# A change to a kernel

A Trainium2 kernel in raw Bass. Each change is traced through the code before it is run; then its result is given, and at the end why.

## The inputs

From the reference program:

~~~python
kernel_name = 'mk_gnn_preln_d4_gnn_r32_2ffb07'
~~~

The reference program's inputs, by name, type and shape:

~~~text
x: float32 [3125, 64]
src: int32 [103125]
dst: int32 [103125]
edge_type_16: int32 [103125]
edge_type_8: int32 [103125]
edge_weight1: float32 [103125, 1]
node_type_4: int32 [3125]
L0_gnn_weight: float32 [8, 64, 64]
L0_gnn_h_bias: float32 [64]
L0_gnn_loop_weight: float32 [64, 64]
L1_gnn_weight: float32 [16, 64, 64]
L2_gnn_weight1: float32 [64, 64]
L2_gnn_weight2: float32 [64, 64]
L3_gnn_Wk: float32 [4, 64, 64]
L3_gnn_Wq: float32 [4, 64, 64]
L3_gnn_Wv: float32 [4, 64, 64]
L3_gnn_Wa: float32 [4, 64, 64]
L3_gnn_rel_att: float32 [4, 8, 16, 16]
L3_gnn_rel_msg: float32 [4, 8, 16, 16]
L3_gnn_rel_pri: float32 [4, 8]
~~~

## The kernel

This version passes the check below. Parts that the changes do not touch are left out, as marked.

~~~python
from contextlib import ExitStack
import concourse.bass as bass
from concourse import mybir
P = 128
F32 = mybir.dt.float32
F16 = mybir.dt.float16
BF16 = mybir.dt.bfloat16
I32 = mybir.dt.int32
ALU = mybir.AluOpType
ACT = mybir.ActivationFunctionType
AX_X = mybir.AxisListType.X
N = 3125
E = 103125
D = 64
NW = -(-N // P)
NP = NW * P
NB = NW + 1
EC = -(-E // P)
CB = -(-NB // 7) * 7
LASTP = E - (P - 1) * EC
LASTN = N - (NW - 1) * P
T = 832
assert T >= EC + NW and T % 32 == 0 and EC // 32 * 32 < EC < EC // 32 * 32 + 32 and EC % 32 < 16
REC = 4
RB = 31
assert EC % (2 * RB) == 0
G = 16
MAXLOC = float(P)
FLAG = 2.0 ** 100
COLS = 2 * T
AW = 68
WPB = 7
ACC0 = 4
BANK = 512
SCRATCH = 17 * T
ACC_BANKS = -(-NW // WPB)
SW = -(-NW // 2)
AC = SW * P
DW = D + 1
WIDE = 8
WB = 4
PARTS = ((0, 7), (7, 13), (13, 19), (19, 25))
HALVES = ((0, 2 * WPB), (2 * WPB, NW))
RING = 64
TAIL = EC % 16
R0, R1, R3 = 8, 16, 8
NT = 4
H, HS = 4, 16
EPS = 1e-5
FAR = 1.0e30
def acc_at(w):
    return (w // WPB) * BANK + ACC0 + (w % WPB) * AW
class Steps:
    def __init__(self, engine, sem):
        self.engine, self.sem, self.done, self.at, self.per = engine, sem, 0, None, 0
    def after(self, instruction):
        self.then(instruction)
        self.wait()
    def then(self, instruction):
        instruction.then_inc(self.sem, 1)
        self.done += 1
    def wait(self, but=0):
        now = self.done - but if self.at is None else self.at * self.per + (self.done - but)
        self.engine.wait_ge(self.sem, now)
    def enter(self, index, per, first=0):
        self.at, self.per, self.entered = index, per, self.done
        self.done -= first * per
    def leave(self, turns, first=0):
        assert self.done + first * self.per - self.entered == self.per, (self.done, self.entered, self.per)
        self.at, self.done = None, self.entered + self.per * turns
class Group:
    def __init__(self, turn, half):
        self.turn, self.half, self.n = turn, half, turn * 2 + half
    def next(self):
        return Group(self.turn + self.half, 1 - self.half)
    def prev(self):
        return Group(self.turn - (1 - self.half), 1 - self.half)
    def second(self):
        return isinstance(self.n, int) and self.n == 1
def gnn_kernel(nc, x, src, dst, edge_type_16, edge_type_8, edge_weight1, node_type_4, w0, bias0,
               loop0, w1, w2a, w2b, wk, wq, wv, wa, rel_att, rel_msg, rel_pri, out):
    table0 = nc.dram_tensor("table0", [NP * R0, D], F32, kind="Internal").ap()
    table1 = nc.dram_tensor("table1", [NP * R1, D], F32, kind="Internal").ap()
    counts = nc.dram_tensor("counts", [2 * NW, P, AC], F32, kind="Internal").ap()
    table3 = nc.dram_tensor("table3", [NP * R3, 2 * D], F32, kind="Internal").ap()
    records = nc.dram_tensor("records", [T * P, REC], I32, kind="Internal").ap()
    resorted = nc.dram_tensor("resorted", [EC * P, REC], I32, kind="Internal").ap()
    squares = [nc.dram_tensor(f"square{i}", [P, P], F32, kind="Internal").ap() for i in range(2)]
    locals_t = nc.dram_tensor("locals_t", [T, P], BF16, kind="Internal").ap()
    sizes = nc.dram_tensor("sizes", [P, 1], F32, kind="Internal").ap()
    split_sums = nc.dram_tensor("split_sums", [NP + COLS, AW], F32, kind="Internal").ap()
    with ExitStack() as ctx:
        def sb(name, shape, dt=F32):
            return ctx.enter_context(nc.sbuf_tensor(name, shape, dt))
        def sem(name):
            return ctx.enter_context(nc.semaphore(name))
        acc = ctx.enter_context(nc.psum_tensor("acc", [P, ACC_BANKS * BANK], F32))
        work = ctx.enter_context(nc.psum_tensor("work", [P, 4 * BANK], F32))
        def bank(i):
            return work[:, i * BANK:(i + 1) * BANK]
        ident = sb("ident", [P, P])
        identb = sb("identb", [P, P], BF16)
        before = sb("before", [P, P])
# ... lines 104 to 133 left out
        def cut(n, dt=F32):
            a = scratch[:, spos[0]:spos[0] + n]
            spos[0] += n
            assert spos[0] <= SCRATCH
            return a.bitcast(dt) if dt != F32 else a
# ... lines 139 to 281 left out
        L = [Layer(n) for n in range(4)]
# ... lines 283 to 286 left out
        s_prod, s_own, s_ownT = sem("s_prod"), sem("s_own"), sem("s_ownT")
        s_gap, s_exp, s_exT, s_ex = sem("s_gap"), sem("s_exp"), sem("s_exT"), sem("s_ex")
        s_mask, s_inner, s_msg = sem("s_mask"), sem("s_inner"), sem("s_msg")
        s_sum, s_split = sem("s_sum"), sem("s_split")
        s_heads, s_runp, s_run, s_factor = sem("s_heads"), sem("s_runp"), sem("s_run"), sem("s_factor")
        s_ended, s_endp, s_endT = sem("s_ended"), sem("s_endp"), sem("s_endT")
        s_cleared, s_scattered, s_again = sem("s_cleared"), sem("s_scattered"), sem("s_again")
        HALF_T = T // 2
        ENDS = 3 * BANK + HALF_T
        W3 = 8 + 3 * H
        CHUNKS = QUADS = -(-NP // BANK)
        CHUNK = COLS // P
        RUNS = NP // P * AW
        TURNS = T // (2 * G)
# ... lines 301 to 313 left out
        def load_rows(sp, g):
            sp.dma_start(recs[:, bass.ds(g.n * G, G), :], records[bass.ds(g.n * (G * P), G * P), :].rearrange("(j p) r -> p j r", p=P)).then_inc(s_rows[g.half], 16)
        def store_table(sp, lay, table, width):
            rows = table.rearrange("(w p r) d -> w p (r d)", p=P, r=width // table.shape[1])
            for w in range(NW):
                sp.wait_ge(lay.taken[w % 2], w // 2 + 1)
                sp.dma_start(rows[w], piece(w, width)).then_inc(lay.stored[w % 4], 16)
                if lay is L[0] and w == 16:
                    sp.wait_ge(s_sorted, 1)
                    for h in range(2):
                        load_rows(sp, Group(0, h))
        def piece(w, width):
            if width == R0 * D:
                return evac[w % 2][:, w // 2 % 2 * width:(w // 2 % 2 + 1) * width]
            return (evac[0][:, :], evac[1][:, :], cs[:, :, :].rearrange("p w d -> p (w d)")[:, 0:width], scratch[:, SCRATCH - width:SCRATCH])[w % 4]
        def wait_stored(engine, lay):
            for i in range(4):
                engine.wait_ge(lay.stored[i], 16 * ((NW + 3 - i) // 4))
        def spread_sp(sp):
            for i in range(2):
                sp.wait_ge(s_located[i], 16 * ((T // G // 4 + 1 - i) // 2))
            sp.wait_ge(s_hm, CHUNKS)
            sp.dma_start(spread, locals_t[0:G, :].rearrange("g e -> (g e)").partition_broadcast(P)).then_inc(s_spread, 16)
            with sp.Fori(1, T // G) as n:
                sp.wait_ge(s_hotT, n)
                sp.sem_inc(sp_held, 1)
                sp.dma_start(spread, locals_t[bass.ds(n * G, G), :].rearrange("g e -> (g e)").partition_broadcast(P)).then_inc(s_spread, 16)
        def finish(sp):
            for g in range(NW // 8):
                sp.wait_ge(s_outx, g + 1)
                sp.dma_start(out[8 * g * P:8 * (g + 1) * P, :].rearrange("(w p) d -> p w d", p=P), xs[:, 8 * g:8 * g + 8, :]).then_inc(s_out, 16)
            sp.wait_ge(s_outx, NW // 8 + 1)
            sp.dma_start(out[(NW - 1) * P:N, :], xs[0:LASTN, NW - 1, :]).then_inc(s_out, 16)
            sp.wait_ge(s_out, 16 * (NW // 8 + 1))
        def load_group(sp, g):
            _, starts = nc.values_load_multi_w_load_instructions(
                start_i[0:1, bass.ds(g.n * G, G)], engines=[sp.engine], min_val=0, max_val=(T - 1) * P,
                skip_runtime_bounds_check_because="starts are sums of counts of edges")
            for k in range(G):
                sp.dma_start(item_recs[:, g.half * G + k, :], records[bass.ds(starts[k], P), :]).then_inc(s_recs[g.half], 16)
        def load_edges(sp, a, to, n, ahead):
            for rows in (slice(0, 7 * 16), slice(7 * 16, P - 1)):
                sp.dma_start(to[rows, :], a[rows.start * n + ahead:rows.stop * n + ahead].rearrange("(p c) -> p c", c=n)).then_inc(s_edges, 16)
            sp.dma_start(to[P - 1:P, 0:LASTP - ahead], a[(P - 1) * n + ahead:E].rearrange("(p c) -> p c", p=1)).then_inc(s_edges, 16)
        def late_weights(sp):
            sp.wait_ge(s_clear, 2)
# ... lines 360 to 374 left out
        def types(sp):
            sp.dma_start(types_i[:, 0:N], node_type_4.partition_broadcast(P)).then_inc(s_types, 16)
        def clear_sums(sp):
            for c in range(0, RUNS, 2 * P):
                n = min(2 * P, RUNS - c)
                sp.dma_start(split_sums[0:NP, :].rearrange("(p r) c -> p (r c)", p=P)[:, c:c + n], zeros[:, 0:2 * n].bitcast(F32)).then_inc(s_cleared, 16)
# ... lines 381 to 418 left out
        def counts_act(act, k):
# ... lines 420 to 423 left out
            for w in range(NW):
                to = keep[w % 2]
                _, (end,) = nc.values_load_multi_w_load_instructions(
                    ends[0:1, w:w + 1], engines=[act.engine], min_val=WIDE, max_val=T + WIDE,
                    skip_runtime_bounds_check_because="ends are counts of tiles, and WIDE")
                if w >= 2 or k > 0:
                    act.wait_ge(s_kept[w % 2], 16 * (w // 2 + k * ((NW + 1 - w % 2) // 2)))
# ... lines 431 to 438 left out
        def degrees_act(act, k, w):
            n_win = (SW, NW - SW)[k]
            for j in range(n_win):
                last = nc.scalar.activation(junk[:, :], keep[w % 2][:, j * P:(j + 1) * P], ACT.Copy, accum_out=degp[:, k * SW + j, w:w + 1])
                last.then_inc(s_degrees, 1)
                act.wait_ge(s_degrees, k * SW * NW + w * n_win + j + 1)
# ... lines 445 to 472 left out
        def quad_blocks(g):
            return range(max(0, 4 * g - 4), min(4 * g, T // G // 4))
        def flags_act(act, b):
            act.wait_ge(s_fourp, b + 1)
            if b >= 2:
                act.wait_ge(s_marked, b - 1)
                act.wait_ge(s_located[b % 2], 16 * (b // 2))
            nc.scalar.activation(evac[b % 2][0:D, 0:BANK // 2].bitcast(BF16), bank(2 + b % 2)[0:D, :], ACT.Copy, scale=FLAG).then_inc(s_fourT, 1)
            act.wait_ge(s_fourT, b + 1)
            act.dma_start(locals_t[b * 4 * G:(b + 1) * 4 * G, :].rearrange("(n j) e -> j n e", j=G),
                          evac[b % 2][0:D:H, 0:BANK // 2].bitcast(BF16).rearrange("q (n e) -> q n e", e=P)).then_inc(s_located[b % 2], 16)
# ... lines 484 to 498 left out
        def gather_group(pool, lay, table, q, many):
            for j in range(many):
                at = (q * G + j) * DW
                pool.indirect_dma_start(ring[:, at:at + D], None, table,
                                        bass.IndirectOffsetOnAxis(stage_row[q % 2][:, j:j + 1], 0)).then_inc(lay.gathered[q % 2], 16)
        def turn_pe(pe, turned, turned_sb, n_rows, source):
            for w in range(NW):
                if w % 4 == 0 and w >= 8:
                    pe.wait_ge(turned_sb, w // 4 - 1)
                if w == HALVES[1][0]:
                    pe.wait_ge(L[0].norm, 2)
                last = nc.tensor.transpose(bank((w // 4) % 2)[0:n_rows, (w % 4) * P:(w % 4 + 1) * P], source(w), ident[:, :])
                if w % 4 == 3 or w == NW - 1:
                    last.then_inc(turned, 1)
        def node_pe(pe, k):
# ... lines 514 to 533 left out
            pe.wait_ge(s_sizes, 1)
            nc.tensor.matmul(sizes_at(0, 1), falls[:, :], ones[:, 0:1], start=False, stop=False, skip_group_check=True).then_inc(s_tiles, 1)
            for w in range(NW):
                pe.wait_ge(lay.turned_sb, w // 4 + 1)
# ... lines 538 to 541 left out
                if w == NW - 1:
                    pe.wait_ge(s_sizes, 2)
                    nc.tensor.matmul(sizes_at(1, NB), totals[:, 0:NB], ones[:, 0:1], start=False, stop=False, skip_group_check=True).then_inc(s_tiles, 1)
                if w >= 2:
                    pe.wait_ge(lay.taken[w % 2], w // 2)
# ... lines 547 to 549 left out
                last.then_inc(lay.made, 1)
                last = nc.tensor.matmul(acc[:, acc_at(w):acc_at(w) + D], lhsT, loop_sb[:, :], start=False, stop=False, skip_group_check=True)
            last.then_inc(lay.summed, 1)
        def sizes_at(i, rows):
            b = ACC_BANKS - 1 if i == 0 else 0
            return acc[0:rows, b * BANK + ACC0 + WPB * AW + i:b * BANK + ACC0 + WPB * AW + i + 1]
        def clear_acc():
            for b in range(ACC_BANKS):
                nc.tensor.matmul(acc[:, b * BANK:(b + 1) * BANK], identb[:, :], zeros[:, :], start=True, stop=False, skip_group_check=True)
        def turn_pairs_pe(pe, lay):
            for p in range(SW):
                n = min(2, NW - 2 * p) * D
                if p % 4 == 0 and p >= 8:
                    pe.wait_ge(lay.turned_sb, p // 4 - 1)
                if p == HALVES[1][0] // 2:
                    pe.wait_ge(lay.norm, 2)
                last = nc.tensor.transpose(bank((p // 4) % 2)[0:n, (p % 4) * P:(p % 4 + 1) * P], hs[:, 2 * p:min(2 * p + 2, NW), :].rearrange("p w d -> p (w d)"), ident[:, :])
                if p % 4 == 3 or p == SW - 1:
                    last.then_inc(lay.turned, 1)
        def made(p, i):
            both = (work, acc)[p % 2]
            return both[:, i * 2 * BANK:(i + 1) * 2 * BANK]
# ... lines 572 to 587 left out
        def edge_pe(pe, k):
# ... lines 589 to 596 left out
            for b in range(4):
                last = nc.tensor.matmul(bank(b), identb[:, :], zeros[:, :], start=True, stop=False, skip_group_check=True)
            last.then_inc(lay.tile, WIDE)
            with pe.Fori(0, TURNS) as it:
                for h in range(2):
# ... lines 602 to 605 left out
                    for j in range(G):
# ... lines 607 to 611 left out
                        for s in range(n_win):
                            last = nc.tensor.matmul(bank(s // 4)[:, s % 4 * P:(s % 4 + 1) * P], wide[(h * G + j) % WIDE][:, s * P:(s + 1) * P], hotb[h][:, j, :],
                                                    start=False, stop=False, skip_group_check=True)
                        last.then_inc(lay.tile, 1)
                    _, slots = nc.values_load_multi_w_load_instructions(
# ... lines 617 to 620 left out
                    for j in range(G):
                        last = nc.tensor.matmul(acc[:, bass.ds(offs_[j], DW)], hot[h][:, j, :], ring[:, bass.ds(slots[j], DW)],
                                                start=False, stop=False, skip_group_check=True)
                    last.then_inc(lay.summed, 1)
            stop_acc(lay)
        def stop_acc(lay):
            for b in range(ACC_BANKS):
                last = nc.tensor.matmul(acc[:, b * BANK:b * BANK + 1], identb[:, :], zeros[:, 0:1], start=False, stop=True, skip_group_check=True)
            last.then_inc(lay.done, 1)
        flat_recs = recs[:, :, :].rearrange("p t r -> p (t r)").bitcast(F32)
# ... lines 631 to 633 left out
        def dense_pe(pe):
# ... lines 635 to 637 left out
            for m in range(4 * QUADS):
                g, i = m // 4, m % 4
                many = min(4, NW - 4 * g)
                pe.wait_ge(s_block[i], 16 * (g * 4 + many))
                if i == 0 and g >= 2:
                    pe.wait_ge(s_catT, g - 1)
                if m == 2:
# ... lines 645 to 655 left out
                if n == 1:
                    for p in range(SW):
                        n_rows = min(2, NW - 2 * p) * D
                        if p % 4 == 0 and p >= 8:
                            pe.wait_ge(s_hsT, p // 4 - 1)
                        last = nc.tensor.transpose(bank(p // 4 % 2)[0:n_rows, p % 4 * P:(p % 4 + 1) * P], hd[:, 2 * p:min(2 * p + 2, NW), :].rearrange("p w d -> p (w d)"), ident[:, :])
# ... lines 662 to 665 left out
                if n == 8:
                    edges_pe(pe)
                if i == 1 and g > 0:
                    combine_pe(pe, g - 1)
            combine_pe(pe, QUADS - 1)
        def ends_pe(pe):
            pe.wait_ge(s_keys, 1)
            for c in range(CHUNK):
                last = nc.tensor.matmul(bank(0)[:, c:c + 1], ends_f[:, c * P:(c + 1) * P], ident[:, 0:1], start=True, stop=True)
            last.then_inc(s_keyp, 1)
        def flag_blocks(n):
            return range(2 * n - 2, min(2 * n, T // G // 4)) if n > 0 else ()
        def flags_pe(pe, b):
            if b == 0:
                pe.wait_ge(s_four, 1)
            if b >= 2:
                pe.wait_ge(s_fourT, b - 1)
            for q in range(4):
                n = 4 * b + q
                last = nc.tensor.matmul(bank(2 + b % 2)[0:D, q * P:(q + 1) * P], four[:, n * G * H:(n + 1) * G * H], identb[:, :], start=True, stop=True)
            last.then_inc(s_fourp, 1)
        def edges_pe(pe):
            pe.wait_ge(s_fourT, T // G // 4)
            for i in range(2):
                for c in range(2):
                    last = nc.tensor.matmul(bank(2 * i + c)[:, 0:HALF_T], identb[:, i * (P - 1):i * (P - 1) + 1].broadcast_to([P, P]), four_col(c), start=True, stop=True)
            last.then_inc(s_edgep, 1)
        def four_col(c):
            return four.rearrange("p (t h) -> p t h", h=H)[:, c * HALF_T:(c + 1) * HALF_T, 0]
        def marks_dve(dve, steps):
            after = steps.after
            for i in range(2):
                dve.wait_ge(s_kept[i], 2 * 16 * ((NW + 1 - i) // 2))
            after(nc.vector.tensor_scalar(local[:, :], local[:, :], MAXLOC, -1.0, ALU.min, ALU.max))
            after(nc.vector.tensor_copy(four.rearrange("p (t h) -> p t h", h=H), local[:, :].unsqueeze(2).broadcast_to([P, T, H])))
            dve.sem_inc(s_four, 1)
            flags = breaks.rearrange("q (n e) -> q n e", e=P)
            nc.vector.memset(flags[:, :, 0:1], -FLAG)
        def flags_dve(dve, blocks):
            flags = breaks.rearrange("q (n e) -> q n e", e=P)
            for b in blocks:
                dve.wait_ge(s_fourT, b + 1)
                t = evac[b % 2][0:D, 0:BANK // 2].bitcast(BF16).rearrange("q (n e) -> q n e", e=P)
                nc.vector.tensor_tensor(flags[:, 4 * b:4 * b + 4, 1:P], t[:, :, 0:P - 1], t[:, :, 1:P], ALU.subtract).then_inc(s_marked, 1)
        def edges_dve(dve, steps):
            dve.wait_ge(s_edgep, 1)
            for c in range(2):
                cols = slice(c * HALF_T, (c + 1) * HALF_T)
                nc.vector.tensor_copy(first_b[:, cols], bank(c)[:, 0:HALF_T])
                steps.after(nc.vector.tensor_copy(last_b[:, cols], bank(2 + c)[:, 0:HALF_T]))
# ... lines 716 to 743 left out
        def rows_dve(dve, steps):
            dve.wait_ge(s_keyp, 1)
            steps.after(nc.vector.scalar_tensor_tensor(end_f[:, :], bank(0)[:, 0:CHUNK], 0.0, spare[:, :], ALU.is_equal, ALU.mult))
            steps.after(nc.vector.scalar_tensor_tensor(end_row[:, :], end_f[:, :], -1.0, bank(0)[:, 0:CHUNK], ALU.add, ALU.add))
        def combine_pe(pe, g):
            pe.wait_ge(s_catT, g + 1)
            if g > 0:
                pe.wait_ge(s_added, g)
            for w in range(4 * g, min(4 * g + 4, NW)):
                rows, cols = slice(w % 2 * D, (w % 2 + 1) * D), slice(w // 2 * P, (w // 2 + 1) * P)
                for n in range(2):
                    last = nc.tensor.matmul(combined(w)[:, w % 4 // 2 * D:(w % 4 // 2 + 1) * D], (sumT, hdT)[n][rows, cols], w2_sb[rows, n, :], start=(n == 0), stop=(n == 1))
            last.then_inc(s_comb, 1)
        def combined(w):
            return acc[:, (2 + w % 2) * BANK:(3 + w % 2) * BANK]
# ... lines 759 to 762 left out
            def wide(a):
                return a.unsqueeze(2).broadcast_to([P, n, D])
# ... lines 765 to 780 left out
            def wide(a):
                return a.unsqueeze(2).broadcast_to([P, n, D])
# ... lines 783 to 793 left out
        def table_dve(dve, steps, k):
            lay = L[k]
            if k == 0:
                return
            for g in range(-(-SW // 4)):
                n = min(4, SW - 4 * g) * P
                rows = P if 8 * g + 8 <= NW else D
                dve.wait_ge(lay.turned, g + 1)
                nc.vector.tensor_copy(hT[0:rows, g * 4 * P:g * 4 * P + n], bank(g % 2)[0:rows, 0:n]).then_inc(lay.turned_sb, 1)
            take_table(dve, lay, 0, (R0, R1)[k] * D)
        def take_table(engine, lay, parity, width, first=0, end=NW):
            for w in range(first, end):
                if w % 2 != parity and lay is not L[0]:
                    continue
                engine.wait_ge(lay.made, min(w - w % 2 + 2, NW) if lay is L[1] else w + 1)
# ... lines 809 to 832 left out
        def edge_dve(dve, steps, k):
# ... lines 834 to 854 left out
            def slots(g):
                half_ring = g.turn % 2 if isinstance(g.turn, int) else g.turn & 1
                return ring[:, bass.ds(half_ring * (2 * G * DW) + g.half * (G * DW), G * DW)].rearrange("p (g c) -> p g c", c=DW)[:, :, 0:D]
            def step(g, left=1, many=G):
                ts = bass.ds(g.n * G, G)
                nc.vector.tensor_scalar(srci[:, :], row16[:, ts], 4, None, ALU.arith_shift_right).then_inc(s_scal, 1)
                dve.wait_ge(s_scal, g.n * 2 + (first * 2 + 1))
                dve.sem_inc(dve_held, 1)
                nc.vector.tensor_scalar(stage_f[g.half][:, 0, :], srci[:, :], -float(k * AC), None, ALU.add).then_inc(s_scal, 1)
                dve.wait_ge(s_scal, g.n * 2 + (first * 2 + 2))
                dve.sem_inc(dve_held, 1)
                for b in range(G // WB):
                    few = slice(b * WB, b * WB + WB)
                    if b == G // WB // 2 and left:
                        stage(g.next(), many == G)
                    nc.vector.tensor_tensor(hotb[g.half][:, few, :], iotab[:, :].unsqueeze(1).broadcast_to([P, WB, P]),
                                            local[:, bass.ds(g.n * G + b * WB, WB)].unsqueeze(2).broadcast_to([P, WB, P]), ALU.is_equal).then_inc(s_hots, 1)
                    dve.wait_ge(lay.tile, g.n * G + b * WB + WB)
                    dve.sem_inc(dve_held, 1)
                    for j in range(b * WB, b * WB + WB):
                        last = nc.vector.tensor_scalar(wide[(g.half * G + j) % WIDE], iotas[:, :], stage_f[g.half][:, 0, j:j + 1], None, ALU.is_equal)
                    last.then_inc(s_wides, 1)
                    dve.wait_ge(s_hots, g.n * (G // WB) + (first * (G // WB) + b + 1))
                    dve.sem_inc(dve_held, 1)
                    last = nc.vector.tensor_copy(hot[g.half][:, few, :], hotb[g.half][:, few, :])
                if many == 0:
                    last.then_inc(s_weighed, 1)
                    return
                dve.wait_ge(lay.gathered[g.half], g.turn * (16 * G) + 16 * many)
                dve.sem_inc(dve_held, 1)
                weight = recs[:, ts, 2].bitcast(F32)
                nc.vector.tensor_tensor(slots(g), slots(g), weight.unsqueeze(2).broadcast_to([P, G, D]), ALU.mult).then_inc(s_weighed, 1)
# ... lines 887 to 891 left out
            step(Group(TURNS - 1, 0), many=TAIL)
            step(Group(TURNS - 1, 1), left=0, many=0)
            dve.wait_ge(lay.done, 1)
        def stage_rows(g, k):
            nc.vector.tensor_copy(stage_row[g.half][:, 0:G], recs[:, bass.ds(g.n * G, G), k]).then_inc(L[k].staged, 1)
# ... lines 897 to 930 left out
        def add2_dve(dve, steps, g):
            n = min(4, NW - 4 * g)
            ws = slice(4 * g, 4 * g + n)
            dve.wait_ge(s_comb, g + 1)
            for odd in range(min(2, n)):
                few = slice(4 * g + odd, 4 * g + n, 2)
                m = (n + 1 - odd) // 2
                steps.after(nc.vector.tensor_tensor(cs[:, few, :], combined(4 * g + odd)[:, 0:m * D].rearrange("p (w d) -> p w d", d=D),
                                                    hist[:, 1, few].unsqueeze(2).broadcast_to([P, m, D]), ALU.mult))
            steps.after(nc.vector.tensor_tensor(xs[:, ws, :], xs[:, ws, :], cs[:, ws, :], ALU.add))
            dve.sem_inc(s_added, 1)
            norm3_dve(dve, steps, g)
        def types_dve(dve, steps):
            dve.wait_ge(s_types, 16)
            steps.after(nc.vector.memset(types_i[:, N:NP], 0))
        def read_falls(engine):
            _, (value,) = nc.values_load_multi_w_load_instructions(
                falls_i[0:1, 0:1], engines=[engine.engine], min_val=0, max_val=EC * P,
                skip_runtime_bounds_check_because="it is a count of edges")
            return value
# ... lines 951 to 978 left out
        def turned_square(pool, to, of):
            for rows in (slice(0, P // 2), slice(P // 2, P)):
                pool.dma_start(to[rows, :], of[:, rows].rearrange("p b -> b p"), allow_slow_non_contiguous=True).then_inc(s_sortp, 16)
        def square(i):
            return work_sq[:, i * P:(i + 1) * P]
        def rel3_pe(pe):
            pe.wait_ge(s_weights3, 16 * (W3 + 6))
            for i in range(2):
                pe.wait_ge(L[1].taken[i], (NW + 1 - i) // 2)
            for r in range(R3):
                last = nc.tensor.transpose(bank(2)[0:D, r * D:(r + 1) * D], att[:, r, :], ident[0:D, 0:D])
            last.then_inc(s_attp, 1)
            pe.wait_ge(s_attT, 1)
            for r in range(R3):
                last = nc.tensor.matmul(bank(3)[0:D, r * D:(r + 1) * D], attT[:, r, :], attT[:, r, :], start=True, stop=True)
            last.then_inc(s_relp, 1)
            pe.wait_ge(s_rel, 1)
        def rel3_dve(dve, steps):
            dve.wait_ge(s_attp, 1)
            nc.vector.tensor_copy(attT[:, :, :].rearrange("p r d -> p (r d)"), bank(2)[0:D, :]).then_inc(s_attT, 1)
            dve.wait_ge(s_relp, 1)
            steps.after(nc.vector.scalar_tensor_tensor(rel3[0:D, :, 0:D], bank(3)[0:D, :].rearrange("p (r d) -> p r d", d=D), float(HS) ** -0.5,
                                                       pri[:, :].unsqueeze(2).broadcast_to([D, R3, D]), ALU.mult, ALU.mult))
            dve.sem_inc(s_rel, 1)
        def node3_pe(pe):
            lay = L[3]
            def turn(g):
                pe.wait_ge(lay.norm, g + 1)
                if g >= 2:
                    pe.wait_ge(lay.turned_sb, g - 1)
                for w in range(4 * g, min(4 * g + 4, NW)):
                    for i in range(2):
                        last = nc.tensor.matmul(bank(g % 2)[i * D:(i + 1) * D, w % 4 * P:(w % 4 + 1) * P], hs[:, w, :], ident[:, :], start=True, stop=True)
                last.then_inc(lay.turned, 1)
# ... lines 1013 to 1038 left out
        def typed_pe(pe, weights, in_psum, in_sbuf, first=0, end=NW):
            for w in range(first, end):
                if w % 8 == 0 and w >= 16:
                    pe.wait_ge(in_sbuf, w // 8 - 1)
                for j in range(2):
                    last = nc.tensor.matmul(bank(2 + w // 8 % 2)[:, (w % 8) * D:(w % 8 + 1) * D], hm[j][:, w * P:(w + 1) * P], weights[:, j, :], start=(j == 0), stop=(j == 1))
                if w % 8 == 7 or w == NW - 1:
                    last.then_inc(in_psum, 1)
        def turned_act(act, signals, g):
            cols = slice(g * BANK, min(g * BANK + BANK, NP))
            act.wait_ge(signals[0], g + 1)
            nc.scalar.activation(hT2[:, cols], bank(g % 2)[:, 0:cols.stop - cols.start], ACT.Copy).then_inc(signals[1], 1)
        def masked_dve(dve, n, g):
            cols = slice(g * BANK, min(g * BANK + BANK, NP))
            dve.wait_ge(turned3[n - 1][1], g + 1)
            for j in range(2):
                last = nc.vector.scalar_tensor_tensor(hm[j][:, cols], types_i[:, cols], half[:, j:j + 1], hT2[:, cols], ALU.is_equal, ALU.mult)
            last.then_inc(s_hm, 1)
# ... lines 1057 to 1059 left out
        def stage3(g):
            nc.vector.tensor_copy(stage_row[g.half][:, 0:G], row8[:, bass.ds(g.n * G, G)]).then_inc(L[3].staged, 1)
# ... lines 1062 to 1075 left out
                n = min(8, NW - 8 * g) * D
                dve.wait_ge(s_qp, g + 1)
                cols = slice(g * 8 * D, g * 8 * D + n)
                rest = geq[:, 0:n]
                after(nc.vector.tensor_copy(q_parts[:, 0, cols], bank(2 + g % 2)[:, 0:n]))
                after(nc.vector.tensor_tensor(rest, bank(2 + g % 2)[:, 0:n], q_parts[:, 0, cols], ALU.subtract))
                dve.sem_inc(s_qn, 1)
                after(nc.vector.tensor_copy(q_parts[:, 1, cols], rest))
                after(nc.vector.tensor_tensor(rest, rest, q_parts[:, 1, cols], ALU.subtract))
                after(nc.vector.tensor_copy(q_parts[:, 2, cols], rest))
            rows_dve(dve, steps)
        def attend_dve(dve, steps):
            lay = L[3]
            def few(b):
                return slice(b * WB, b * WB + WB)
            def front(g):
                dve.wait_ge(s_spread, 16 * (g.n + 1))
                dve.sem_inc(dve_held, 1)
                nc.vector.tensor_scalar(hotT.rearrange("p g e -> p (g e)"), spread, part_flag[:, 0:1], None, ALU.is_equal).then_inc(s_hotT, 1)
            def separate(g, first=False):
                ts = bass.ds(g.n * G, G)
                if not first and not g.second():
                    dve.wait_ge(s_sum, g.n - 1)
                    dve.sem_inc(dve_held, 1)
                nc.vector.tensor_tensor(mark[g.half][:, :, 0], local[:, ts], first_b[:, ts], ALU.is_equal).then_inc(s_mask, 1)
                nc.vector.tensor_tensor(mark[g.half][:, :, 1], local[:, ts], last_b[:, ts], ALU.is_equal).then_inc(s_mask, 1)
                dve.wait_ge(s_mask, g.n * 4 + 2)
                dve.sem_inc(dve_held, 1)
                nc.vector.tensor_tensor(masked[g.half][:, :], mark[g.half][:, :, 0], mark[g.half][:, :, 1], ALU.add).then_inc(s_mask, 1)
                dve.wait_ge(s_mask, g.n * 4 + 3)
                dve.sem_inc(dve_held, 1)
                nc.vector.scalar_tensor_tensor(masked[g.half][:, :], masked[g.half][:, :], 1000.0, local[:, ts], ALU.mult, ALU.add).then_inc(s_mask, 1)
                dve.wait_ge(s_mask, g.n * 4 + 4)
                dve.sem_inc(dve_held, 1)
                for b in range(G // WB):
                    last = nc.vector.tensor_tensor(inner[g.half][:, few(b), :], iota[:, 0:P].unsqueeze(1).broadcast_to([P, WB, P]),
                                                   masked[g.half][:, few(b)].unsqueeze(2).broadcast_to([P, WB, P]), ALU.is_equal)
                last.then_inc(s_inner, 1)
            def step(g, first=False, left=2):
                at = bass.ds(g.n * P, P)
                dve.wait_ge(s_picked, g.n + 1)
                dve.sem_inc(dve_held, 1)
                if left > 0:
                    front(g.next())
                dve.wait_ge(lay.gathered[g.half], (g.turn + 1) * (16 * G))
                dve.sem_inc(dve_held, 1)
                nc.vector.tensor_tensor(prod, rows3[g.half][:, :, 0:D], work[:, BANK:3 * BANK].rearrange("p (g d) -> p g d", d=D), ALU.mult).then_inc(s_prod, 1)
                nc.vector.tensor_copy(falls_at[0:D, :], breaks[:, at])
                dve.wait_ge(s_prod, g.n + 1)
                dve.sem_inc(dve_held, 1)
                nc.vector.tensor_reduce(own, prod.rearrange("p g (h d) -> p (g h) d", d=HS), AX_X, ALU.add).then_inc(s_own, 1)
                dve.wait_ge(s_ownT, g.n + 1)
                dve.sem_inc(dve_held, 1)
                steps.then(nc.vector.tensor_tensor_scan(top[0:D, :], falls_at[0:D, :], bank(3)[0:D, 0:P], -FLAG, ALU.add, ALU.max))
                steps.wait()
                dve.sem_inc(dve_held, 1)
                steps.then(nc.vector.tensor_tensor_scan(top[0:D, P - 2::-1], falls_at[0:D, P - 1:0:-1], top[0:D, P - 2::-1], top[0:D, P - 1:P], ALU.add, ALU.max))
                steps.wait()
                dve.sem_inc(dve_held, 1)
                nc.vector.tensor_tensor(gap[0:D, :], bank(3)[0:D, 0:P], top[0:D, :], ALU.subtract).then_inc(s_gap, 1)
                last = nc.vector.tensor_copy(edge_max[:, bass.ds(g.n, 1), :].rearrange("q o c -> q (o c)"), top[0:D, 0:P:P - 1])
                if left == 0:
                    last.then_inc(s_heads, 1)
                separate(g, first)
                dve.wait_ge(s_ex, g.n + 1)
                dve.sem_inc(dve_held, 1)
                nc.vector.tensor_tensor(msg[g.half][:, :, 0:D].rearrange("p g (h d) -> p g h d", d=HS), rows3[g.half][:, :, D:2 * D].rearrange("p g (h d) -> p g h d", d=HS),
                                        msg[g.half][:, :, D:AW].unsqueeze(3).broadcast_to([P, G, H, HS]), ALU.mult).then_inc(s_msg, 1)
                if left > 1:
                    dve.wait_ge(s_msg, g.n + 1)
                    dve.sem_inc(dve_held, 1)
                    stage3(g.next().next())
            front(Group(0, 0))
            for h in range(2):
                cols = (slice(0, D), slice(D, AW))[h]
                o = heads[0:D, :, cols]
                i = ident[0:D, 0:D].rearrange("q (j h) -> q j h", h=H)
                if h == 0:
                    o = o.rearrange("q j (h d) -> q j h d", d=HS)
                    i = i.unsqueeze(3).broadcast_to([D, G, H, HS])
                steps.after(nc.vector.tensor_copy(o, i))
            pipeline(dve, step, steps, 4)
            steps.wait()
        def attend_pe(pe):
            for b in range(ACC_BANKS):
                nc.tensor.matmul(acc[:, b * BANK:(b + 1) * BANK], identb[:, :], zeros[:, :], start=True, stop=False, skip_group_check=True)
            def pick(g, first=False):
                _, offsets = nc.values_load_multi_w_load_instructions(
                    q_off[0:1, bass.ds(g.n * G, G)], engines=[pe.engine], min_val=0, max_val=(NW - 1) * D,
                    skip_runtime_bounds_check_because="tiles' windows are below NW")
                pe.wait_ge(s_hotT, g.n + 1)
                pe.sem_inc(pe_held, 1)
                if not first:
                    pe.wait_ge(s_prod, g.n)
                    pe.sem_inc(pe_held, 1)
                for j in range(G):
                    for i in range(3):
                        last = nc.tensor.matmul(work[:, BANK + j * D:BANK + (j + 1) * D], hotT[:, j, :], q_parts[:, i, bass.ds(offsets[j], D)], start=(i == 0), stop=(i == 2))
                last.then_inc(s_picked, 1)
            def step(g, first=False, left=2):
                pe.wait_ge(s_own, g.n + 1)
                pe.sem_inc(pe_held, 1)
                if not first and not g.second():
                    pe.wait_ge(s_split, g.n - 1)
                    pe.sem_inc(pe_held, 1)
                if g.second():
                    pe.wait_ge(s_ex, 1)
                nc.tensor.transpose(bank(3)[0:D, 0:P], own, ident[:, :]).then_inc(s_ownT, 1)
                if left > 0:
                    pick(g.next())
                pe.wait_ge(s_exp, g.n + 1)
                pe.sem_inc(pe_held, 1)
                nc.tensor.transpose(bank(3)[:, 0:D], ex[0:D, :], ident[0:D, 0:D]).then_inc(s_exT, 1)
                if left == 0:
                    spread_max(0, 3 * 4)
                if not first:
                    add(g.prev())
                if left == 0:
                    pe.wait_ge(s_heads, 2)
                    spread_max(3 * 4, G)
            def spread_max(first, end):
                pe.wait_ge(s_heads, 1)
                for j in range(first, end):
                    last = nc.tensor.matmul(bank(j // 4 % 3)[0:AW, j % 4 * (2 * T // G):(j % 4 + 1) * (2 * T // G)], heads[0:D, j, :], edge_max[:, :, :].rearrange("q n c -> q (n c)"), start=True, stop=True)
                last.then_inc(s_runp, 1)
            def add(g, last=False):
                _, offsets = nc.values_load_multi_w_load_instructions(
                    acc_off[0:1, bass.ds(g.n * G, G)], engines=[pe.engine], min_val=acc_at(0), max_val=acc_at(NW - 1),
                    skip_runtime_bounds_check_because="tiles' windows are below NW")
                pe.wait_ge(s_inner, g.n + 1)
                pe.sem_inc(pe_held, 1)
                pe.wait_ge(s_msg, g.n + 1)
                pe.sem_inc(pe_held, 1)
                for j in range(G):
                    nc.tensor.matmul(acc[:, bass.ds(offsets[j], AW)], inner[g.half][:, j, :], msg[g.half][:, j, :], start=False, stop=False, skip_group_check=True)
                if last:
                    pe.wait_ge(s_split, T // G - 1)
                else:
                    pe.wait_ge(s_ex, g.n + 2)
                    pe.sem_inc(pe_held, 1)
                for j in range(G):
                    last = nc.tensor.matmul(bank(3)[0:AW, 2 * j:2 * j + 2], msg[g.half][:, j, :], mark[g.half][:, j, :], start=True, stop=True)
                last.then_inc(s_sum, 1)
            pe.wait_ge(s_qn, -(-NW // 8))
            pick(Group(0, 0), True)
            pipeline(pe, step)
            add(Group(TURNS - 1, 1), True)
            for b in range(ACC_BANKS):
                last = nc.tensor.matmul(acc[:, b * BANK:b * BANK + 1], identb[:, :], zeros[:, 0:1], start=False, stop=True, skip_group_check=True)
            last.then_inc(L[3].done, 1)
        def attend_act(act):
            def step(g, first=False, left=2):
                act.wait_ge(s_gap, g.n + 1)
                act.sem_inc(act_held, 1)
                nc.scalar.activation(ex[0:D, :], gap[0:D, :], ACT.Exp).then_inc(s_exp, 1)
                act.wait_ge(s_exT, g.n + 1)
                act.sem_inc(act_held, 1)
                nc.scalar.activation(msg[g.half][:, :, D:AW], bank(3)[:, 0:D].rearrange("p (g h) -> p g h", h=H), ACT.Copy).then_inc(s_ex, 1)
                if not first:
                    keep_split(g.prev())
            def keep_split(g):
                act.wait_ge(s_sum, g.n + 1)
                act.sem_inc(act_held, 1)
                nc.scalar.activation(split[0:AW, bass.ds(g.n * (2 * G), 2 * G)], bank(3)[0:AW, 0:2 * G], ACT.Copy).then_inc(s_split, 1)
            pipeline(act, step)
        def attend_last(act):
            act.wait_ge(s_sum, T // G)
            nc.scalar.activation(split[0:AW, COLS - 2 * G:COLS], bank(3)[0:AW, 0:2 * G], ACT.Copy).then_inc(s_split, 1)
        def attend_pool(pool):
            lay = L[3]
            wait_stored(pool, lay)
            with pool.Fori(0, TURNS) as it:
                for h in range(2):
                    pool.wait_ge(lay.staged, it * 2 + (h + 1))
                    pool.sem_inc(pool_held, 1)
                    for j in range(G):
                        pool.indirect_dma_start(rows3[h][:, j, :], None, table3,
                                                bass.IndirectOffsetOnAxis(stage_row[h][:, j:j + 1], 0)).then_inc(lay.gathered[h], 16)
            pool.wait_ge(s_cleared, 16 * -(-RUNS // (2 * P)))
            for c in range(CHUNK):
                pool.wait_ge(s_endT, 1 + (c >= 7))
                pool.indirect_dma_start(split_sums, bass.IndirectOffsetOnAxis(end_row[:, c:c + 1], 0), ended[:, c, :], None).then_inc(s_scattered, 16)
            pool.wait_ge(s_scattered, 16 * CHUNK)
            pool.dma_start(again, split_sums[0:NP, :].rearrange("(w p) c -> p w c", p=P)).then_inc(s_again, 16)
        def join_pe(pe):
            pe.wait_ge(s_split, T // G)
            pe.wait_ge(s_ended, 1)
            for c in range(CHUNK):
                last = nc.tensor.transpose(bank(c // 7)[:, c % 7 * AW:(c % 7 + 1) * AW], run[0:AW, c * P:(c + 1) * P], ident[0:AW, 0:AW])
                if c % 7 == 6 or c == CHUNK - 1:
                    last.then_inc(s_endp, 1)
        def join_act(act):
            attend_last(act)
            act.wait_ge(s_run, 1)
            nc.scalar.activation(run_max[0:AW, :], run_max[0:AW, :], ACT.Exp).then_inc(s_factor, 1)
        def join_dve(dve, steps):
            after = steps.after
            order = run_max[0:AW, :].rearrange("q (n j c) -> q n j c", j=G, c=2)
            for b in range(4):
                if b % 3 == 0:
                    dve.wait_ge(s_runp, b // 3 + 1)
                last = nc.vector.tensor_copy(order[:, :, 4 * b:4 * b + 4, :], bank(b % 3)[0:AW, 0:8 * (T // G)].rearrange("q (j n c) -> q n j c", j=4, c=2))
                if b == 2:
                    last.then_inc(s_heads, 1)
            after(last)
            after(nc.vector.tensor_tensor_scan(run[0:AW, :], run_breaks[0:AW, :], run_max[0:AW, :], -FLAG, ALU.add, ALU.max))
            after(nc.vector.tensor_tensor_scan(run[0:AW, COLS - 2::-1], run_breaks[0:AW, COLS - 1:0:-1], run[0:AW, COLS - 2::-1], run[0:AW, COLS - 1:COLS], ALU.add, ALU.max))
            after(nc.vector.tensor_tensor(run_max[0:AW, :], run_max[0:AW, :], run[0:AW, :], ALU.subtract))
            dve.sem_inc(s_run, 1)
            dve.wait_ge(s_factor, 1)
            dve.wait_ge(s_split, T // G)
            after(nc.vector.tensor_tensor(split[0:AW, :], split[0:AW, :], run_max[0:AW, :], ALU.mult))
            after(nc.vector.tensor_tensor_scan(run[0:AW, :], joined[0:AW, 0:COLS], split[0:AW, :], 0.0, ALU.mult, ALU.add))
            dve.sem_inc(s_ended, 1)
            for i in range(2):
                dve.wait_ge(s_endp, i + 1)
                n = min(7, CHUNK - 7 * i)
                nc.vector.tensor_copy(ended[:, 7 * i:7 * i + n, :], bank(i)[:, 0:n * AW].rearrange("p (k c) -> p k c", c=AW)).then_inc(s_endT, 1)
        def shares(dve, g):
            ws = slice(4 * g, min(4 * g + 4, NW))
            n = ws.stop - ws.start
            for i in range(2):
                last = nc.vector.tensor_tensor(twice[:, ws, i * D:(i + 1) * D].rearrange("p w (h d) -> p w h d", d=HS), again[:, ws, 0:D].rearrange("p w (h d) -> p w h d", d=HS),
                                               den[:, ws, :].unsqueeze(3).broadcast_to([P, n, H, HS]), ALU.mult)
            last.then_inc(s_twice2, 1)
        def output3_dve(dve, steps):
            after = steps.after
            dve.wait_ge(L[3].done, 1)
            dve.wait_ge(s_again, 16)
            for b in range(ACC_BANKS):
                n = min(WPB, NW - WPB * b)
                ws = slice(WPB * b, WPB * b + n)
                a = acc[:, b * BANK + ACC0:b * BANK + ACC0 + n * AW].rearrange("p (w c) -> p w c", c=AW)
                after(nc.vector.tensor_tensor(again[:, ws, :], again[:, ws, :], a, ALU.add))
            after(nc.vector.tensor_scalar(den[:, :, :], again[:, :, D:AW], 1.0e-30, None, ALU.max))
            after(nc.vector.reciprocal(den[:, :, :], den[:, :, :]))
            shares(dve, 0)
            for g in range(CHUNKS):
                if g + 1 < CHUNKS:
                    shares(dve, g + 1)
                masked_dve(dve, 2, g)
                if g == 4:
                    add_out(dve, 0)
            for g in range(1, -(-NW // 8)):
                add_out(dve, g)
        def add_out(dve, g):
            n = min(8, NW - 8 * g)
            dve.wait_ge(s_outp, g + 1)
            nc.vector.tensor_tensor(xs[:, 8 * g:8 * g + n, :], xs[:, 8 * g:8 * g + n, :], bank(2 + g % 2)[:, 0:n * D].rearrange("p (w d) -> p w d", d=D), ALU.add).then_inc(s_outx, 1)
        def output3_pe(pe):
            turned, turned_sb = turned3[1]
            for g in range(CHUNKS + 1):
                if g < CHUNKS:
                    pe.wait_ge(s_twice2, g + 1)
                    if g >= 2:
                        pe.wait_ge(turned_sb, g - 1)
                    for w in range(4 * g, min(4 * g + 4, NW)):
                        last = nc.tensor.transpose(bank(g % 2)[:, (w % 4) * P:(w % 4 + 1) * P], twice[:, w, :], ident[:, :])
                    last.then_inc(turned, 1)
# ... lines 1335 to 1337 left out
        def pipeline(engine, step, steps=None, per=0):
# ... lines 1339 to 1341 left out
            with engine.Fori(1, turns - 1) as it:
# ... lines 1343 to 1346 left out
                if steps:
                    steps.leave(turns - 2, 1)
            step(Group(turns - 1, 0), left=1)
            step(Group(turns - 1, 1), left=0)
        @block.sync
        def _(sp):
# ... lines 1353 to 1425 left out
        def _(pe):
            pe.wait_ge(s_const, 1)
            node_pe(pe, 0)
            pe.wait_ge(s_sizes, 3)
            nc.tensor.matmul(sizes_at(2, NB), before[0:NB, 0:NB], small[0:NB, 0:1], start=False, stop=False, skip_group_check=True).then_inc(s_tiles, 1)
            pe.wait_ge(s_sizes, 4)
            nc.tensor.matmul(sizes_at(3, NB), before[0:NB, 0:NB], small[0:NB, 1:2], start=False, stop=False, skip_group_check=True).then_inc(s_tiles, 1)
            pe.wait_ge(s_sizes, 5)
            for i in range(2):
# ... lines 1435 to 1616 left out
_INS = ['x', 'src', 'dst', 'edge_type_16', 'edge_type_8', 'edge_weight1', 'node_type_4', 'L0_gnn_weight',
        'L0_gnn_h_bias', 'L0_gnn_loop_weight', 'L1_gnn_weight', 'L2_gnn_weight1', 'L2_gnn_weight2',
        'L3_gnn_Wk', 'L3_gnn_Wq', 'L3_gnn_Wv', 'L3_gnn_Wa', 'L3_gnn_rel_att', 'L3_gnn_rel_msg', 'L3_gnn_rel_pri']
def kernel(**inputs):
# ... lines 1621 to 1623 left out
    from concourse.bass_utils import run_bass_kernel_spmd as _run
    nc = _bacc.Bacc("TRN2", target_bir_lowering=False, num_devices=1)
    arrays, args = {}, []
    for name in _INS:
        a = _np.ascontiguousarray(inputs[name])
        arrays[f"in_{name}_dram"] = a
        args.append(nc.dram_tensor(f"in_{name}_dram", a.shape, _mybir.dt.from_np(a.dtype), kind="ExternalInput").ap())
    out = nc.dram_tensor("out_0_dram", (N, D), _mybir.dt.from_np(_np.dtype("float32")), kind="ExternalOutput").ap()
# ... lines 1632 to 1635 left out
~~~

## The check

Each version is built for the chip and then run in the instruction-level simulator with its race detector on. The run must end, and the outputs must be finite and agree with the reference within bounds. A version can fail by a data race, a semaphore race, a deadlock, NaN or inf, wrong values, a read of memory that it has not written, or a refusal by the build. The simulator fills memory that was never written with NaN and refuses most reads of bytes that still belong to an earlier tile.

## Change 1, to the kernel above

~~~diff
--- before.py
+++ after.py
@@ -1173,10 +1173,12 @@
                         last = nc.tensor.matmul(work[:, BANK + j * D:BANK + (j + 1) * D], hotT[:, j, :], q_parts[:, i, bass.ds(offsets[j], D)], start=(i == 0), stop=(i == 2))
                 last.then_inc(s_picked, 1)
             def step(g, first=False, left=2):
+                if left == 0:
+                    add(g.prev(), ahead=True)
                 pe.wait_ge(s_own, g.n + 1)
                 pe.sem_inc(pe_held, 1)
                 if not first and not g.second():
-                    pe.wait_ge(s_split, g.n - 1)
+                    pe.wait_ge(s_split, g.n - (left > 0))
                     pe.sem_inc(pe_held, 1)
                 if g.second():
                     pe.wait_ge(s_ex, 1)
@@ -1186,11 +1188,10 @@
                 pe.wait_ge(s_exp, g.n + 1)
                 pe.sem_inc(pe_held, 1)
                 nc.tensor.transpose(bank(3)[:, 0:D], ex[0:D, :], ident[0:D, 0:D]).then_inc(s_exT, 1)
+                if not first and left > 0:
+                    add(g.prev())
                 if left == 0:
                     spread_max(0, 3 * 4)
-                if not first:
-                    add(g.prev())
-                if left == 0:
                     pe.wait_ge(s_heads, 2)
                     spread_max(3 * 4, G)
             def spread_max(first, end):
@@ -1198,7 +1199,7 @@
                 for j in range(first, end):
                     last = nc.tensor.matmul(bank(j // 4 % 3)[0:AW, j % 4 * (2 * T // G):(j % 4 + 1) * (2 * T // G)], heads[0:D, j, :], edge_max[:, :, :].rearrange("q n c -> q (n c)"), start=True, stop=True)
                 last.then_inc(s_runp, 1)
-            def add(g, last=False):
+            def add(g, last=False, ahead=False):
                 _, offsets = nc.values_load_multi_w_load_instructions(
                     acc_off[0:1, bass.ds(g.n * G, G)], engines=[pe.engine], min_val=acc_at(0), max_val=acc_at(NW - 1),
                     skip_runtime_bounds_check_because="tiles' windows are below NW")
@@ -1211,7 +1212,7 @@
                 if last:
                     pe.wait_ge(s_split, T // G - 1)
                 else:
-                    pe.wait_ge(s_ex, g.n + 2)
+                    pe.wait_ge(s_ex, g.n + 2 - ahead)
                     pe.sem_inc(pe_held, 1)
                 for j in range(G):
                     last = nc.tensor.matmul(bank(3)[0:AW, 2 * j:2 * j + 2], msg[g.half][:, j, :], mark[g.half][:, j, :], start=True, stop=True)
@@ -1225,13 +1226,15 @@
             last.then_inc(L[3].done, 1)
         def attend_act(act):
             def step(g, first=False, left=2):
+                if left == 0:
+                    keep_split(g.prev())
                 act.wait_ge(s_gap, g.n + 1)
                 act.sem_inc(act_held, 1)
                 nc.scalar.activation(ex[0:D, :], gap[0:D, :], ACT.Exp).then_inc(s_exp, 1)
                 act.wait_ge(s_exT, g.n + 1)
                 act.sem_inc(act_held, 1)
                 nc.scalar.activation(msg[g.half][:, :, D:AW], bank(3)[:, 0:D].rearrange("p (g h) -> p g h", h=H), ACT.Copy).then_inc(s_ex, 1)
-                if not first:
+                if not first and left > 0:
                     keep_split(g.prev())
             def keep_split(g):
                 act.wait_ge(s_sum, g.n + 1)
~~~

### Trace

1. The hunks in order.
 - PE `step`, top: when `left == 0`, `add(g.prev(), ahead=True)` runs first. It touches `acc`, bank(3), `msg`, `mark`, `inner`, s_inner, s_msg, s_ex, s_sum.
 - PE `step`: the s_split threshold becomes `g.n - (left > 0)`.
 - PE `step`, tail: `add(g.prev())` only for `left > 0`; with `left == 0` both `spread_max` calls (banks 0 to 2, s_heads, s_runp) follow the ex transpose.
 - `add` gains `ahead`; its s_ex threshold becomes `g.n + 2 - ahead`.
 - ACT `step`: when `left == 0`, `keep_split(g.prev())` (bank(3), `split`, s_sum, s_split) moves before the s_gap wait; the old place is kept for `left > 0`.

2. Numbers. T = 832, G = 16, so TURNS = 26 and T // G = 52. The last step is `step(Group(turns - 1, 1), left=0)`, n = 51, half 1. Its prev is Group(25, 0), n = 50, half 0. The step before it is n = 50 with left=1. Parts of `pipeline` are left out, but its last two calls are printed.

3. Ordinary trips, n = 1 and n = 20. At n = 1 `g.second()` skips the s_split wait and waits s_ex >= 1. At n = 20 `left > 0` is True, so s_split >= 19 as before, and `add(19)` waits s_ex >= 19 + 2 - 0 = 21. Bools are ints, so the values in the loop are those of the old code. At n = 20 PE writes bank(3) in this order: own transpose, ex transpose, then the sums of group 19. The first write is behind s_split >= 19, which is the copy of group 18. The rule of the design is therefore that the old sums are copied out before anything new goes into bank(3).

4. Does the last step deadlock? PE at n = 51 first needs s_inner >= 51 and s_msg >= 51. DVE gives both inside its step 50: `separate(50)` needs s_sum >= 49, and the msg multiply needs s_ex >= 51. ACT gives s_ex = 51 in its step 50 after s_exT >= 51, which PE's step 50 issued. So `add(50)` proceeds and raises s_sum to 51. ACT's `keep_split(50)` waits s_sum >= 51 and raises s_split to 51. PE then waits `s_split >= 51 - 0 = 51`. DVE step 51 raises s_own to 52 without needing the new work, PE transposes, and ACT gets s_gap 52. The cycle is open, so there is no hang.

5. Operands of the early `add(50)`. It reads `msg[0]`, columns 0:D by DVE (s_msg 51) and D:AW by ACT (s_ex 51). The threshold `50 + 2 - 1 = 51` covers exactly the ACT write. `mark[0]` and `inner[0]` come before s_inner 51 in DVE's step, and the marks are behind `s_mask >= g.n * 4 + 2`. All inputs are written.

6. Bank(3) as target of the early `add(50)`. The output is `bank(3)[0:AW, 2 * j:2 * j + 2]`, columns 0 to 31 on 68 partitions. Who last used these bytes? In step 50 PE wrote the ex transpose to `bank(3)[:, 0:D]`, read by ACT before s_ex = 51, so that reader is covered. After that, PE's step 50 ran `add(49)`: it wrote the sums of group 49 to the same columns 0 to 31 and raised s_sum to 50. The reader of those is ACT's `keep_split(49)` at the end of step 50: wait s_sum >= 50, copy `bank(3)[0:AW, 0:2 * G]` into `split`, `then_inc(s_split, 1)`, giving s_split = 50.

7. Question: what makes PE's `add(50)` wait for s_split = 50? List PE's waits after the group-49 sums are issued.
 - `pe.wait_ge(s_inner, 51)`: DVE's step 50, which needs s_sum >= 49 and s_ownT 51, no split.
 - `pe.wait_ge(s_msg, 51)`: DVE after s_ex >= 51.
 - `pe.wait_ge(s_ex, 51)`: ACT's copy into `msg[0]`, which stands before `keep_split(g.prev())` in ACT's step 50.
 The old order had three further waits before bank(3) was touched in step 51: s_own 52, `s_split >= 50`, s_exp 52. The new order places the s_split wait behind the call to `add`, so it no longer guards this write.

8. Could an indirect route give the order? For s_split = 50 to be implied, one of s_inner 51, s_msg 51 or s_ex 51 must be raised after `keep_split(49)`. ACT raises s_ex 51 earlier in its stream, and the next ACT increment after the copy is s_exp 52, which this add does not await. DVE's wait on s_sum concerns PE, not ACT's read. Pool's gathers do not touch s_split. PE's last split wait, in step 50, was s_split >= 49, the copy of group 48. No route exists.

9. By hand: PE finishes the group-49 sums, s_sum = 50. With s_inner, s_msg and s_ex all at 51, PE issues 16 matmuls into `acc` and then 16 into bank(3) columns 0 to 31. ACT wakes on s_sum >= 50 at about the same time and reads those columns. The `acc` matmuls give some distance, but no semaphore holds PE back, so the read of group 49 and the write of group 50 are unordered. The Trainium skill's PSUM page says that TensorE writing and ScalarE reading one bank and quadrant at once is a collision, and that PSUM must be guarded by semaphore per bank and quadrant.

10. The later write in the same step. The own transpose to `bank(3)[0:D, 0:P]` is behind s_split >= 51, which is `keep_split(50)`, itself after `keep_split(49)` on ACT. That write is ordered. The stricter threshold is right there, only too late for the sums before it.

11. ACT's early `keep_split(50)`. It waits s_sum >= 51 and reads sums that PE completed. The next writer of bank(3) waits s_split 51. The final `add(51, True)` waits s_split >= T // G - 1 = 51, already met; ACT's read of the ex transpose for group 51 must precede its sums. In the printed code s_msg >= 52 from DVE follows s_ex >= 52, so it does. `attend_last` waits s_sum >= 52 and makes s_split 52. The counts agree.

12. `spread_max` in the last step. It waits s_heads >= 1, raised by DVE's edge_max copy in step 51. That stands after the prod read of banks 1 and 2, whose completion is awaited by `s_prod >= 52`. The second call waits s_heads >= 2 from `join_dve` as before. Bank 0 has no reader inside attend. DVE needs only s_runp 1 to go on. This closes.

13. DVE's `separate(51)` writes `mark[1]` and `inner[1]` after s_sum >= 50, i.e. after group 49's matmuls on PE. The early add uses half 0. No conflict.

14. Weighing: no deadlock, no missing data, legal operands, counts consistent. One fault remains and needs no unseen line: the sums of group 50 are written to bank(3) columns 0 to 31 with nothing ordering them after ACT's copy of group 49's sums. The race detector should report it whatever the timing of the run, before any wrong value could be compared. The forecast is a data race between PE and ACT in PSUM bank 3 of `work`.

Verdict before the run: it fails with a data race (chance of passing: 5 in 100).

### Result

The version failed with a data race.

~~~text
PsumBankConflict: PSUM bank conflict (core 0): PE WRITE(work) and the earlier Activation READ(work) both use PSUM bank 7, partitions 0-31, and nothing orders them: the earlier instruction is Activation instruction #1048 and engine PE is only synchronized with Activation instructions through #1047.
Prior Instruction I-3160 : ACT Activation out=[dt.float32@recs_set+1568:[[3328, 68], [1, 32]]] in=[dt.float32@work_set+1536:[[2048, 68], [1, 32]], 0, 1, 0] func=ActivationFunctionType.Copy  update:S[s_split]++1
Current Instruction I-10606 :  PE Matmult out=[dt.float32@work_set+1536:[[2048, 68], [1, 2]]] in=[dt.float32@mark0_set:[[32, 128], [1, 2]], dt.float32@kvq_set+1024:[[5600, 128], [1, 68]]] start_tensor_calc=True stop_tensor_calc=True tile_size=(128, 128) tile_position=(0, 0) 
~~~

## Trying a fix

Steps 6 to 9 found this fault. The Activation READ, I-3160 with its `s_split` update, is the copy in `keep_split(49)`; the PE WRITE, I-10606, is the two-column `mark0`/`msg` matmul of the early `add(50)`. That add must first await `s_split` 50.

~~~diff
--- before.py
+++ after.py
@@ -1213,4 +1213,6 @@
                     pe.wait_ge(s_split, T // G - 1)
                 else:
+                    if ahead:
+                        pe.wait_ge(s_split, g.n)
                     pe.wait_ge(s_ex, g.n + 2 - ahead)
                     pe.sem_inc(pe_held, 1)
~~~

For group 50, `g.n` is 50, the count that `keep_split(49)` leaves, so all sixteen sums follow its read. That copy needs only `s_sum` 50 from PE's preceding step, so no cycle forms. The increment to 51 follows these sums and cannot race with the wait. The `acc` matmuls stay ahead of it. The remaining risk is a hidden second fault in the reordered tail or in left-out lines of `pipeline`; the printed counts show none. Chance of passing: 90 in 100.

The patched version passed the check.

The pass confirms that ordering the early sums after `keep_split(49)` closes the race and that the printed order does not deadlock; the patched version was not run on a chip. The patch cures the fault and gives up only the overlap of those bank(3) sums with the copy. The wait could also stand before the early `add` call in `step`, but would then hold the `acc` matmuls too.

## Why change 1 failed

The deciding rule, from the Trainium skill's PSUM page, is that TensorE and ScalarE must be ordered per bank and quadrant. Before the change, `pe.wait_ge(s_split, g.n - 1)` gave that order in the last step, ahead of every write to bank(3). A chip could be harmed, by a collision error with wrong reads or by group 49's sums being overwritten.

The trace in hindsight. The forecast was right, by the real cause. Steps 6 to 8 decided it.

Step 7 is false in "three further waits before bank(3) was touched in step 51": two waits, s_own 52 and s_split 50, precede the own transpose into bank(3), and s_exp 52 follows it. Step 8 is false in "the next ACT increment after the copy is s_exp 52": `keep_split(50)` now comes first and raises s_split to 51. Neither changes the finding.

The result settles the missing order. The absence of a deadlock (step 4) and the other closures fit the patched version's pass. `pipeline` is partly left out, but its last two calls are printed.

To carry over. When a peeled last step moves a PSUM write ahead of the waits that used to precede it, list those waits and check that the write's remaining ones cover the bank's last reader on the other engine, not merely an earlier instruction in that engine's stream.
